# A change to a kernel

A Trainium2 kernel in raw Bass. Each change is traced through the code before it is run; then its result is given, and at the end why.

## The inputs

The reference program's inputs, by name, type and shape:

~~~text
x: float32 [16, 128, 256]
ctx_2048: float32 [16, 128, 256]
mask_Bx1xSxS_fk0: float32 [16, 1, 128, 128]
L0_attn_w_qkv: float32 [768, 256]
L0_attn_b_qkv: float32 [768]
L0_attn_w_out: float32 [256, 256]
L0_attn_b_out: float32 [256]
L0_xattn_Wq: float32 [256, 256]
L0_xattn_Wk: float32 [256, 256]
L0_xattn_Wv: float32 [256, 256]
L0_xattn_Wo: float32 [256, 256]
L0_xattn_gate: float32 [1, 32, 1, 1]
L0_ffn_w_gate: float32 [1024, 256]
L0_ffn_w_up: float32 [1024, 256]
L0_ffn_w_down: float32 [256, 1024]
L0_ffn_ln_weight: float32 [1024]
L1_attn_q_w: float32 [256, 256]
L1_attn_q_b: float32 [256]
L1_attn_k_w: float32 [256, 256]
L1_attn_k_b: float32 [256]
L1_attn_v_w: float32 [256, 256]
L1_attn_v_b: float32 [256]
L1_attn_o_w: float32 [256, 256]
L1_attn_o_b: float32 [256]
L1_xattn_ln_w: float32 [256]
L1_xattn_ln_b: float32 [256]
L1_xattn_wq: float32 [2048, 256]
L1_xattn_wq_scale: float32 []
L1_xattn_q_in_scale: float32 [256]
L1_xattn_wqx: float32 [2048, 256]
L1_xattn_wqx_scale: float32 []
L1_xattn_qx_in_scale: float32 [256]
L1_xattn_wk: float32 [1024, 256]
L1_xattn_wk_scale: float32 []
L1_xattn_k_in_scale: float32 [256]
L1_xattn_wv: float32 [1024, 256]
L1_xattn_wv_scale: float32 []
L1_xattn_v_in_scale: float32 [256]
L1_xattn_w_kv_x: float32 [2048, 256]
L1_xattn_qln_w: float32 [128]
L1_xattn_qln_b: float32 [128]
L1_xattn_kln_w: float32 [128]
L1_xattn_kln_b: float32 [128]
L1_xattn_qxln_w: float32 [128]
L1_xattn_qxln_b: float32 [128]
L1_xattn_kxln_w: float32 [128]
L1_xattn_kxln_b: float32 [128]
L1_xattn_wproj: float32 [256, 4096]
L1_xattn_proj_w_scale: float32 []
L1_xattn_proj_in_scale: float32 []
L1_xattn_proj_smooth: float32 [4096]
L1_ffn_gamma: float32 [256]
L1_ffn_W: float32 [256, 256]
L2_attn_q_w: float32 [256, 256]
L2_attn_q_b: float32 [256]
L2_attn_k_w: float32 [256, 256]
L2_attn_k_b: float32 [256]
L2_attn_v_w: float32 [256, 256]
L2_attn_v_b: float32 [256]
L2_attn_o_w: float32 [256, 256]
L2_attn_o_b: float32 [256]
L2_xattn_Wi: float32 [768, 16]
L2_xattn_bi: float32 [16]
L2_xattn_Wf: float32 [768, 16]
L2_xattn_bf: float32 [16]
L2_xattn_ln_scale: float32 [256]
L2_ffn_W1: float32 [512, 256]
L2_ffn_b1: float32 [512]
L2_ffn_W2: float32 [512, 512]
L2_ffn_b2: float32 [512]
L2_ffn_W3: float32 [256, 512]
L2_ffn_b3: float32 [256]
L3_attn_Wq: float32 [256, 256]
L3_attn_Wkv: float32 [256, 128]
L3_attn_Wo: float32 [256, 256]
L3_attn_W1: float32 [256, 64]
L3_attn_b1: float32 [64]
L3_attn_W2: float32 [64, 1]
L3_attn_b2: float32 [1]
L3_xattn_Wh: float32 [2, 128, 128]
L3_xattn_wg_w: float32 [256, 256]
L3_xattn_wo_w: float32 [256, 256]
L3_xattn_gn_gamma: float32 [256]
L3_xattn_gn_beta: float32 [256]
L3_ffn_Wr: float32 [256, 32]
L3_ffn_Wg: float32 [32, 256, 176]
L3_ffn_Wu: float32 [32, 256, 176]
L3_ffn_Wd: float32 [32, 176, 256]
L3_ffn_Wsg: float32 [256, 704]
L3_ffn_Wsu: float32 [256, 704]
L3_ffn_Wsd: float32 [704, 256]
L3_ffn_Wse: float32 [256, 1]
~~~

## The kernel

This version passes the check below. Parts that the changes do not touch are left out, as marked.

~~~python
from contextlib import ExitStack
import numpy as np
import concourse.bass as bass
from concourse import mybir
ALU = mybir.AluOpType
ACT = mybir.ActivationFunctionType
F32 = mybir.dt.float32
BF16 = mybir.dt.bfloat16
I32 = mybir.dt.int32
X = mybir.AxisListType.X
B, S, D = 16, 128, 256
C = D // 128
# ... lines 13 to 17 left out
        self.sem, self.per = sem, per
    def after(self, b, k=None):
        return b * self.per + (self.per if k is None else k)
class Steps:
    def __init__(self, eng, sem):
        self.eng, self.sem, self.n = eng, sem, 0
# ... lines 24 to 33 left out
        self.bank = [ctx.enter_context(nc.psum_tensor(f"bank{i}", [128, 512], F32)) for i in range(8)]
        sb = lambda name, shape, dt=F32: ctx.enter_context(nc.sbuf_tensor(name, shape, dt))
        self.x = sb("x_sb", [128, B, D])
        self.ident = sb("ident", [128, 128])
# ... lines 38 to 45 left out
        self.xnT = sb("xnT", [128, C, 128])
# ... lines 47 to 54 left out
class Phase:
    def __init__(self, kit, ctx, name):
        self.kit, self.ctx, self.name, self.nc = kit, ctx, name, kit.nc
# ... lines 58 to 61 left out
        at = 0
# ... lines 63 to 69 left out
    def sb(self, name, shape, dt=F32):
        return self.ctx.enter_context(self.nc.sbuf_tensor(f"{self.name}_{name}", shape, dt))
# ... lines 72 to 74 left out
    def batch_sem(self, name, per=1):
        return BatchSem(self.sem(name), per)
# ... lines 77 to 84 left out
        ph = Phase(kit, ctx, "load")
# ... lines 86 to 130 left out
def norm_vector(kit, dve, b, out, side=None):
# ... lines 132 to 135 left out
def turn_tensor(kit, pe, out, tile, n=C):
    for c in range(n):
        last = pe.transpose(out[:, c * 128:(c + 1) * 128], tile[:, c * 128:(c + 1) * 128], kit.ident[:, :])
# ... lines 139 to 145 left out
def project(kit, pe, out, xT, w):
    n = xT.shape[1]
    for k in range(n):
        last = pe.matmul(out, xT[:, k, :], w[:, k, :], start=(k == 0), stop=(k == n - 1))
    return last
# ... lines 151 to 159 left out
        self.kit = ph.kit
        self.kit.side = 1 - self.kit.side
        self.own, self.found, self.root = ph.sem("norm_own"), ph.sem("norm_found"), ph.sem("norm_root")
    def vector(self, dve):
        kit = self.kit
# ... lines 165 to 169 left out
        kit, rstd = self.kit, self.kit.rstd[:, B - 1:B]
# ... lines 171 to 179 left out
        kit = ph.kit
        self.kit, self.side = kit, 1 - kit.side
        self.meanvar, self.rstd = kit.moments[self.side], kit.roots[self.side]
        self.counted, self.found, self.root = ph.batch_sem("left_counted"), ph.sem("left_found"), ph.sem("left_root")
        self.normed = ph.sem("left_normed")
# ... lines 185 to 203 left out
class Weights:
# ... lines 205 to 207 left out
    def sb(self, name, shape, dt=F32):
        return self.group.ctx.enter_context(self.group.nc.sbuf_tensor(f"{self.name}_{name}", shape, dt))
# ... lines 210 to 230 left out
        self.wq, self.wqr, self.wk, self.wkr, self.wv, self.wo = (
            self.sb(n, [128, C, D]) for n in ("wq", "wqr", "wk", "wkr", "wv", "wo"))
# ... lines 233 to 259 left out
        self.wq, self.wk, self.wv, self.wo = (self.sb(n, [128, C, D]) for n in ("wq", "wk", "wv", "wo"))
        self.bcol, self.bv, self.bo = self.sb("bcol", [128, 2, C]), self.sb("bv", [128, D]), self.sb("bo", [128, D])
        self.mask = self.sb("mask", [128, 2, 4, 128])
# ... lines 263 to 293 left out
        self.mask, self.ln_scale = self.sb("mask", [128, 2, 128]), self.sb("ln_scale", [128, D])
# ... lines 295 to 322 left out
        self.wq, self.wqr, self.wk, self.wkr, self.wv, self.wo = (
            self.sb(n, [128, C, D]) for n in ("wq", "wqr", "wk", "wkr", "wv", "wo"))
        self.w1, self.b1, self.w2, self.b2 = self.sb("w1", [128, C, 128]), self.sb("b1", [128, 1]), self.sb("w2", [128, 1]), self.sb("b2", [128, 1])
        self.rope, self.mask, self.before = self.sb("rope", [128, 4, C, 128]), self.sb("mask", [128, 2, 128]), self.sb("before", [128, 128])
# ... lines 327 to 356 left out
def L0_attn(kit):
    nc, bank = kit.nc, kit.bank
    SCALE = float(D) ** -0.5
    AHEAD = 3
    with ExitStack() as ctx:
        ph = Phase(kit, ctx, "L0a")
        pre_norm, leaving, weights = Norm(ph), Leaving(ph), kit.weights["L0a"]
        w, wo, bcol, bv, bo = weights.w, weights.wo, weights.bcol, weights.bv, weights.bo
        xnT = [kit.xnT, ph.sb("xnT1", [128, C, 128])]
# ... lines 366 to 373 left out
        normed, turned, xT_ready = ph.batch_sem("normed"), ph.batch_sem("turned"), ph.batch_sem("xT_ready")
        qk_made, v_made = ph.batch_sem("qk_made"), ph.batch_sem("v_made")
        qk_ready, v_ready = ph.batch_sem("qk_ready"), ph.batch_sem("v_ready")
        scored, top_ready, p_ready = ph.batch_sem("scored"), ph.batch_sem("top_ready"), ph.batch_sem("p_ready")
# ... lines 378 to 380 left out
        oT_ready, y_made, biased = ph.batch_sem("oT_ready"), ph.batch_sem("y_made"), ph.batch_sem("biased")
# ... lines 382 to 461 left out
        def _(dve):
# ... lines 463 to 465 left out
            def turn(b, odd, at_b):
# ... lines 467 to 471 left out
                if scoring:
                    dve.wait_ge(scored.sem, scored.after(b + 1))
# ... lines 474 to 493 left out
                if here:
                    dve.wait_ge(y_made.sem, y_made.after(b))
# ... lines 496 to 505 left out
class Heads:
    SLOTS = 4
    def __init__(self, ph, H, sets=1, by_tanh=False):
        self.ph, self.kit, self.H, self.d, self.sets = ph, ph.kit, H, D // H, sets
        self.groups = H // 4
        self.headmask = ph.sb("headmask", [128, H])
        self.select = ph.sb("select", [128, H], BF16)
        self.qT = ph.sb("qT", [128, C, 128])
        self.kT = [ph.sb(f"kT{s}", [128, C, 128]) for s in range(sets)]
        self.kM = [ph.sb(f"kM{s}", [128, H, 128]) for s in range(sets)]
# ... lines 516 to 519 left out
        self.topT = ph.sb("topT", [128, sets, 128], BF16)
# ... lines 521 to 526 left out
        self.scored, self.top_found = ph.batch_sem("scored", n), ph.batch_sem("top_found", n)
        self.top_split = ph.batch_sem("top_split")
        self.top_turned, self.topT_ready = ph.batch_sem("top_turned"), ph.batch_sem("topT_ready")
        self.shifted, self.p_ready, self.mixed = ph.batch_sem("shifted", n), ph.batch_sem("p_ready", n), ph.batch_sem("mixed", n)
# ... lines 531 to 541 left out
    def select_vector(self, dve, step):
        ident, H = self.kit.ident, self.H
        step(dve.memset(self.parts[:, :, :], 0.0))
        step(dve.tensor_tensor(self.select[:, :], ident[:, 0:H], ident[:, H:2 * H], ALU.add))
        dve.tensor_tensor(self.select[:, :], self.select[:, :], ident[:, 2 * H:3 * H], ALU.add).then_inc(self.select_made, 1)
# ... lines 547 to 553 left out
    def tensor(self, pe, b, mask, mask_T, after_scores=None, after_shifts=None):
        H, kM, qT = self.H, self.kM, self.qT
        for s in range(self.sets):
            pe.wait_ge(self.k_masked.sem, self.k_masked.after(b, s + 1))
            pe.wait_ge(self.k_masked_pool.sem, self.k_masked_pool.after(b, s + 1))
            for g in range(self.groups):
# ... lines 560 to 564 left out
                pe.matmul(out, qT[:, c, :], kM[s][:, 4 * g:4 * g + 4, :],
                          start=not started, stop=True).then_inc(self.scored.sem, 1)
# ... lines 567 to 582 left out
        for n in range(self.sets * self.groups):
# ... lines 584 to 597 left out
            last.then_inc(self.shifted.sem, 1)
# ... lines 599 to 607 left out
    def scalar(self, act, b):
        act.wait_ge(self.top_turned.sem, self.top_turned.after(b))
        act.copy(self.topT[:, :, :], self.turn_bank[:, 0:self.sets * 64].bitcast(BF16)).then_inc(self.topT_ready.sem, 1)
        for n in range(self.sets * self.groups):
            act.wait_ge(self.shifted.sem, self.shifted.after(b, n + 1))
# ... lines 613 to 620 left out
        act.copy(self.oT[:, :, :], self.turn_bank[:, 0:D]).then_inc(self.oT_ready.sem, 1)
    def pool(self, pool, b, k_ready):
        for s in range(self.sets):
            pool.wait_ge(k_ready.sem, k_ready.after(b, s + 1))
            self.spread_keys(pool, s, 1).then_inc(self.k_masked_pool.sem, 1)
    def maxima_vector(self, dve, b, step):
        for n in range(self.sets * self.groups):
            s, g = divmod(n, self.groups)
            dve.wait_ge(self.scored.sem, self.scored.after(b, n + 1))
# ... lines 630 to 653 left out
    def normalize_vector(self, dve, b, step):
# ... lines 655 to 657 left out
        dve.tensor_tensor(self.o[:, :].rearrange("p (h e) -> p h e", h=self.H), mix,
                          self.inv[:, 0, :].unsqueeze(2).to_broadcast([128, self.H, self.d]),
# ... lines 660 to 689 left out
    return dve.tensor_tensor(kit.x[:, bass.ds(b, 1), :], kit.x[:, bass.ds(b, 1), :], y, ALU.add)
def row(ap):
    return ap.rearrange("(a n) -> a n", a=1)
def chunked(ap):
# ... lines 694 to 700 stand in the diff
        kit = ph.kit
        self.ph, self.kit = ph, kit
        self.headmask, self.rowselect = weights.headmask, weights.rowselect
        self.select = ph.sb("select", [128, self.SLOTS], BF16)
        self.qT = [ph.sb(f"qT{i}", [128, C, 128]) for i in range(self.SETS)]
        self.kT = ph.sb("kT", [128, C, 128])
        self.kM = [[ph.sb(f"kM{i}{s}", [128, C, self.SLOTS, 128]) for s in range(2)] for i in range(self.SETS)]
        self.v = [[ph.sb(f"v{i}{s}", [128, self.H, self.WIDE]) for s in range(2)] for i in range(self.SETS)]
        self.top, self.rest = ph.sb("top", [128, 2, self.H]), ph.sb("rest", [128, 2, self.H])
        self.parts, self.topT = ph.sb("parts", [128, self.ROUNDS, 128], BF16), ph.sb("topT", [128, self.ROUNDS, 128], BF16)
        self.P = ph.sb("P", [128, 2, self.ROWS, 512])
# ... lines 712 to 716 left out
        self.work_bank, self.raw_bank, self.out_bank = kit.bank[2:6], kit.bank[6], kit.bank[7]
        self.top_out = [kit.bank[s][:, 0:128].bitcast(BF16) for s in range(2)]
        self.y_out = self.out_bank[:, 0:D]
        self.scored, self.top_found, self.shifted, self.p_ready = (ph.batch_sem(n, 16) for n in ("scored", "top_found", "shifted", "p_ready"))
# ... lines 721 to 731 left out
            pool.memset(t[:, :, self.d:self.d + 1], 1.0).then_inc(self.made_once, 1)
        pool.memset(self.level[:, :], -1.0).then_inc(self.made_once, 1)
        pool.memset(self.parts[:, :, :], 0.0).then_inc(self.made_once, 1)
    def select_vector(self, dve):
# ... lines 736 to 777 stand in the diff
            pe.wait_ge(self.raw_ready.sem, self.raw_ready.after(b, i))
        for r in range(self.ROWS):
            pe.wait_ge(self.p_ready.sem, self.p_ready.after(b, 4 * i + r + 1))
            for j in range(self.SLOTS):
                last = pe.matmul(self.raw_bank[32 * j:32 * j + 32, r * 128:(r + 1) * 128], self.v[n][s][:, 16 * c + 4 * r + j, :],
                                 self.P[:, i % 2, r, j * 128:(j + 1) * 128], start=True, stop=True, tile_position=(0, 32 * j))
# ... lines 784 to 794 left out
    def exp_scalar(self, act, b, i):
        for r in range(self.ROWS):
            act.wait_ge(self.shifted.sem, self.shifted.after(b, 4 * i + r + 1))
            act.activation(self.P[:, i % 2, r, :], self.work_bank[r][:, :], ACT.Exp, bias=self.level[:, :]).then_inc(self.p_ready.sem, 1)
    def raw_scalar(self, act, b, i):
        act.wait_ge(self.mixed.sem, self.mixed.after(b, i + 1))
        act.copy(self.raw[:, i % 2, :], self.raw_bank[:, :]).then_inc(self.raw_ready.sem, 1)
    def topT_scalar(self, act, b, s):
        act.wait_ge(self.top_turned.sem, self.top_turned.after(b, s + 1))
        act.copy(self.topT[:, 2 * s:2 * s + 2, :], self.top_out[s]).then_inc(self.topT_ready.sem, 1)
    def maxima_vector(self, dve, b, i):
        s, c = divmod(i, C)
        for r in range(self.ROWS):
            dve.wait_ge(self.scored.sem, self.scored.after(b, 4 * i + r + 1))
            dve.tensor_reduce(self.top[:, s, 16 * c + 4 * r:16 * c + 4 * r + 4],
                              self.work_bank[r][:, :].rearrange("p (h k) -> p h k", h=4), X, ALU.max,
# ... lines 811 to 822 left out
    def normalize_vector(self, dve, b, i, gate, step):
# ... lines 824 to 826 left out
        inv = self.inv[:, :].rearrange("p (r j) -> p r j", r=self.ROWS)
# ... lines 828 to 832 left out
        last = dve.tensor_tensor(out.rearrange("p (r j e) -> p r j e", r=self.ROWS, j=self.SLOTS), m[:, :, :, 0:self.d],
                                 inv.unsqueeze(3).to_broadcast([128, self.ROWS, self.SLOTS, self.d]), ALU.mult)
# ... lines 835 to 847 left out
def L0_xattn(kit):
    nc, bank = kit.nc, kit.bank
    H = 32
    d = D // H
    with ExitStack() as ctx:
        ph = Phase(kit, ctx, "L0x")
        pre_norm, leaving, weights = Norm(ph), Leaving(ph), kit.weights["L0x"]
        at = QuadRows(ph, weights)
        SETS = at.SETS
        wq, wqr, wk, wkr, wv, wo = weights.wq, weights.wqr, weights.wk, weights.wkr, weights.wv, weights.wo
        rope, gate = weights.rope, weights.gate
        turned_part = ph.sb("part", [128, C, 128])
        ctxT = ph.sb("ctxT", [128, SETS, C, 128])
        mask = ph.sb("mask", [128, SETS, 2, 4, 128])
# ... lines 862 to 871 stand in the diff
            dram = kit.dram
            def load_context(b, n):
                sp.dma_start(ctxT[:, n:n + 1, :, :], dram["ctxT"][bass.ds(b, 1)].rearrange("a (k p) n -> p a k n", p=128)).then_inc(ctx_loaded.sem, 16)
            def load_mask(b, n):
                sp.dma_start(mask[:, n:n + 1, :, :, :], dram["maskrows"][bass.ds(b, 1)].rearrange("a p i c n -> p a i c n")).then_inc(mask_loaded.sem, 16)
            def replace(b, n):
                sp.wait_ge(ctx_loaded.sem, ctx_loaded.after(b + SETS - 1))
                sp.sem_inc(turns, 1)
                sp.wait_ge(v_made.sem, v_made.after(b))
                sp.sem_inc(turns, 1)
                load_context(b + SETS, n)
                sp.wait_ge(mask_loaded.sem, mask_loaded.after(b + SETS - 1))
                sp.sem_inc(turns, 1)
                sp.wait_ge(at.shifted.sem, at.shifted.after(b, 8))
                sp.sem_inc(turns, 1)
                load_mask(b + SETS, n)
            for b in range(SETS):
# ... lines 889 to 892 left out
            times = (B - SETS) // SETS
            with sp.Fori(0, times) as t:
                for i in range(SETS):
                    replace(t * SETS + i, i)
            for b in range(times * SETS, B - SETS):
                replace(b, b % SETS)
        @block.tensor
        def _(pe):
            weights.wait(pe)
            def turn(b, n, at_b):
                here, behind, ahead, entering = 0 <= at_b < B, 1 <= at_b <= B, 0 <= at_b + 1 < B, at_b + 2 < B
                here_n, ahead_n, enter_n, behind_n = n, (n + 1) % SETS, (n + 2) % SETS, (n + 2) % SETS
# ... lines 905 to 913 left out
                def shift_free(i, r):
                    if ahead:
                        pe.wait_ge(at.top_found.sem, at.top_found.after(b + 1, 4 * i + r + 1))
                    elif i >= 1:
# ... lines 918 to 920 left out
                def scores(i):
                    if i == 0:
                        pe.wait_ge(q_ready.sem, q_ready.after(b + 1))
                        pe.wait_ge(k_ready.sem, k_ready.after(b + 1))
                        pe.wait_ge(ck_ready.sem, ck_ready.after(b + 1))
                        pe.wait_ge(mask_loaded.sem, mask_loaded.after(b + 1))
                    at.scores_tensor(pe, ahead_n, i, mask[:, ahead_n, 0, :, :], score_free)
                def shifts(i):
                    if i % C == 0:
                        pe.wait_ge(at.topT_ready.sem, at.topT_ready.after(b, i // C + 1))
                    at.shifts_tensor(pe, here_n, i, mask[:, here_n, 1, :, :], shift_free)
# ... lines 932 to 935 left out
                if entering:
# ... lines 937 to 940 left out
                    elif ahead:
                        pe.wait_ge(kT_ready.sem, kT_ready.after(b + 1))
                    turn_tensor(kit, pe, bank[0], kit.xn)
                    project_T(pe, bank[0][:, D:2 * D], wk, ctxT[:, enter_n, :, :]).then_inc(turned.sem, 1)
                if behind:
                    at.mix_tensor(pe, b - 1, behind_n, 3)
                if here:
# ... lines 948 to 956 stand in the diff
                if here:
                    at.mix_tensor(pe, b, here_n, 0)
                if behind:
                    pe.wait_ge(at.o_part.sem, at.o_part.after(b - 1))
                    turn_tensor(kit, pe, at.out_bank, at.o).then_inc(at.o_turned.sem, 1)
                if here:
                    shifts(1)
                if entering:
                    pe.wait_ge(xT_ready.sem, xT_ready.after(b + 2))
                    pe.wait_ge(ck_ready.sem, ck_ready.after(b + 2))
                    project_T(pe, bank[0], wk, kit.xnT)
                    project_T(pe, bank[0][:, D:2 * D], wkr, kit.xnT).then_inc(k_made.sem, 1)
# ... lines 969 to 972 left out
                if behind:
                    pe.wait_ge(at.oT_ready.sem, at.oT_ready.after(b - 1))
                    project(kit, pe, at.y_out, at.oT, wo).then_inc(y_made.sem, 1)
                if here:
                    shifts(2)
                    if behind:
                        pe.wait_ge(y_read.sem, y_read.after(b - 1))
                    at.turn_raw_tensor(pe, b, 0)
# ... lines 981 to 987 stand in the diff
                if ahead:
                    scores(3)
                if here:
                    at.mix_tensor(pe, b, here_n, 2)
                if ahead:
                    if entering:
                        pe.wait_ge(kT_ready.sem, kT_ready.after(b + 2))
                    at.turn_top_tensor(pe, b + 1, 0)
                if here:
                    at.turn_raw_tensor(pe, b, 1)
# ... lines 998 to 1014 stand in the diff
                if at_b == -2:
                    pre_norm.scalar(act)
                    act.activation(gate[:, :], gate[:, :], ACT.Tanh).then_inc(gated, 1)
                if behind:
# ... lines 1019 to 1022 left out
                    at.exp_scalar(act, b, 0)
                if entering:
                    for j in range(at.SLOTS):
                        last = act.activation(at.kM[enter_n][1][:, :, j, :], bank[0][:, D:2 * D].rearrange("p (c n) -> p c n", c=C),
                                              ACT.Copy, scale=at.headmask[:, j:j + 1])
# ... lines 1028 to 1033 stand in the diff
                    act.copy(at.oT[:, :, :], at.out_bank[:, 0:D]).then_inc(at.oT_ready.sem, 1)
                if here:
                    at.exp_scalar(act, b, 1)
                    at.raw_scalar(act, b, 1)
                    at.exp_scalar(act, b, 2)
                    at.raw_scalar(act, b, 2)
                if ahead:
                    at.topT_scalar(act, b + 1, 0)
                if here:
                    at.exp_scalar(act, b, 3)
# ... lines 1044 to 1052 stand in the diff
            at.constants_pool(pool)
        @block.vector
        def _(dve):
            dve.sem_inc(normed.sem, 1)
# ... lines 1057 to 1062 left out
            def rotate(b, psum, made, rows, out, ready):
                part = turned_part[:, :, :]
                dve.wait_ge(made.sem, made.after(b))
                step(dve.tensor_tensor(part, psum[:, D:2 * D], rope[:, rows + 1, :, :], ALU.mult))
                step(dve.tensor_tensor(out[:, :, :], psum[:, 0:D], rope[:, rows, :, :], ALU.mult))
                dve.tensor_tensor(out[:, :, :], out[:, :, :], part, ALU.add).then_inc(ready.sem, 1)
                dve.wait_ge(ready.sem, ready.after(b))
            def spread_keys(b, n):
                for c in range(C):
                    last = dve.tensor_tensor(at.kM[n][0][:, c, :, :], at.kT[:, c, :].unsqueeze(1).to_broadcast([128, at.SLOTS, 128]),
                                             at.headmask[:, :].unsqueeze(2).to_broadcast([128, at.SLOTS, 128]), ALU.mult)
                last.then_inc(k_ready.sem, 1)
            def turn(b, n, at_b):
                here, behind, ahead, entering = 0 <= at_b < B, 1 <= at_b <= B, 0 <= at_b + 1 < B, at_b + 2 < B
                enter_n = (n + 2) % SETS
# ... lines 1078 to 1080 left out
                if at_b + 3 < B:
                    dve.wait_ge(turned.sem, turned.after(b + 2))
# ... lines 1083 to 1101 left out
                if behind:
                    dve.wait_ge(y_made.sem, y_made.after(b - 1))
                    add_residual(kit, dve, b - 1, at.y_out).then_inc(y_read.sem, 1)
                if behind and at_b != B:
                    dve.wait_ge(y_read.sem, y_read.after(b - 1))
# ... lines 1107 to 1120 left out
class RowHeads:
    ROWS, SLOTS, WIDE = 4, 4, 32
    MADE = 3
    def __init__(self, ph, weights):
        kit = ph.kit
        self.ph, self.kit, self.H, self.d = ph, kit, 16, 16
        self.headmask, self.rowselect = weights.headmask, weights.rowselect
        self.select = ph.sb("select", [128, self.SLOTS], BF16)
        self.qT = [ph.sb(f"qT{i}", [128, C, 128]) for i in range(2)]
        self.kM = [ph.sb(f"kM{i}", [128, C, 2, 128]) for i in range(2)]
        self.v = [ph.sb(f"v{i}", [128, self.H, self.WIDE]) for i in range(2)]
        self.top, self.rest = ph.sb("top", [128, self.H]), ph.sb("rest", [128, self.H])
        self.parts, self.topT = ph.sb("parts", [128, 128], BF16), ph.sb("topT", [128, 128], BF16)
# ... lines 1134 to 1137 left out
        self.turn_bank, self.qk_bank, self.work_bank = kit.bank[0], kit.bank[1], kit.bank[2:6]
# ... lines 1139 to 1142 left out
        self.heads_ready, self.v_ready = ph.batch_sem("heads_ready"), ph.batch_sem("v_ready")
        self.scored, self.top_found = ph.batch_sem("scored", 4), ph.batch_sem("top_found", 4)
        self.top_split, self.top_turned, self.topT_ready = (ph.batch_sem(n) for n in ("top_split", "top_turned", "topT_ready"))
        self.shifted, self.p_ready = ph.batch_sem("shifted", 4), ph.batch_sem("p_ready", 4)
# ... lines 1147 to 1156 left out
    def select_vector(self, dve):
        dve.tensor_copy(self.select[:, :], self.rowselect[:, :]).then_inc(self.made_once, 1)
    def rows_of(self, r):
        return slice(32 * r, 32 * r + 32)
    def head(self, r, j):
        return 8 * (j // 2) + 2 * r + j % 2
    def mask_tensor(self, pe, mask):
        pe.sem_inc(self.masking, 1)
        for c in range(4):
            for r in range(self.ROWS):
                rows = self.rows_of(r)
                pe.matmul(self.work_bank[r][32 * c:32 * c + 32, :], self.kit.identb[rows, rows],
                          mask[rows, c, :].unsqueeze(1).to_broadcast([32, 4, 128]), start=True, stop=False,
                          tile_position=(32 * r, 32 * c))
    def scores_tensor(self, pe, b, odd, mask):
        qT, kM = self.qT[odd], self.kM[odd]
        pe.wait_ge(self.heads_ready.sem, self.heads_ready.after(b))
        mask(pe)
        for c in range(C):
            for r in range(self.ROWS):
                rows = self.rows_of(r)
                last = pe.matmul(self.work_bank[r][:, c * 256:(c + 1) * 256], qT[rows, c, :], kM[rows, c, :, :],
                                 start=False, stop=(c == C - 1))
                if c == C - 1:
                    last.then_inc(self.scored.sem, 1)
    def shifts_tensor(self, pe, b, odd, mask_T):
        qT, kM = self.qT[odd], self.kM[odd]
        pe.wait_ge(self.topT_ready.sem, self.topT_ready.after(b))
        mask_T(pe)
        for j in range(self.SLOTS):
            for r in range(self.ROWS):
                rows = self.rows_of(r)
                pe.matmul(self.work_bank[r][:, j * 128:(j + 1) * 128], kM[rows, j // 2, j % 2, :], qT[rows, j // 2, :],
                          start=False, stop=False)
        for j in range(self.SLOTS):
            for r in range(self.ROWS):
                rows = self.rows_of(r)
                last = pe.matmul(self.work_bank[r][:, j * 128:(j + 1) * 128], self.select[rows, j:j + 1].to_broadcast([32, 128]),
                                 self.topT[rows, :], start=False, stop=(j == self.SLOTS - 1))
                if j == self.SLOTS - 1:
                    last.then_inc(self.shifted.sem, 1)
# ... lines 1198 to 1207 left out
    def turn_raw_tensor(self, pe, b):
        turn_tensor(self.kit, pe, self.out_bank, self.raw, self.ROWS).then_inc(self.raw_turned.sem, 1)
    def leave_tensor(self, pe, b, wo, y_made):
# ... lines 1211 to 1213 left out
        project(self.kit, pe, self.y_out, self.oT, wo).then_inc(y_made.sem, 1)
    def exp_scalar(self, act, b):
        for r in range(self.ROWS):
            act.wait_ge(self.shifted.sem, self.shifted.after(b, r + 1))
            act.activation(self.P[:, r, :], self.work_bank[r][:, :], ACT.Exp).then_inc(self.p_ready.sem, 1)
    def raw_scalar(self, act, b):
        act.wait_ge(self.mixed.sem, self.mixed.after(b))
        act.copy(self.raw[:, :], self.raw_bank[:, :]).then_inc(self.raw_ready.sem, 1)
    def topT_scalar(self, act, b):
        act.wait_ge(self.top_turned.sem, self.top_turned.after(b))
        act.copy(self.topT[:, :], self.top_out).then_inc(self.topT_ready.sem, 1)
    def maxima_vector(self, dve, b, step):
        for r in range(self.ROWS):
            dve.wait_ge(self.scored.sem, self.scored.after(b, r + 1))
# ... lines 1228 to 1259 left out
def masked_attention(kit, name, prefix, swap, meanwhile=None):
    nc, bank = kit.nc, kit.bank
    H = 16
    d = D // H
    SCALE = float(d) ** -0.5
    with ExitStack() as ctx:
        ph = Phase(kit, ctx, name)
        pre_norm, leaving = Norm(ph), Leaving(ph)
        weights = kit.weights[name] if name in kit.weights else MaskedWeights(ph, name, prefix, swap)
        at = RowHeads(ph, weights)
        wq, wk, wv, wo = weights.wq, weights.wk, weights.wv, weights.wo
        bcol, bv, bo, mask = weights.bcol, weights.bv, weights.bo, weights.mask
        maskb = ph.sb("maskb", [128, 2, 4, 128], BF16)
        dve_own, made_once = ph.sem("dve_own"), ph.sem("made_once")
        (normed, turned, xT_ready, qk_made, v_made, y_made, y_read, biased) = (
            ph.batch_sem(n) for n in ("normed", "turned", "xT_ready", "qk_made", "v_made", "y_made", "y_read", "biased"))
# ... lines 1276 to 1404 left out
class L1xWeights:
    D_HEAD, NH, G = 128, 16, 8
# ... lines 1407 to 1412 left out
        self.kit, self.ctx = kit, ExitStack()
        ph = Phase(kit, self.ctx, "L1w")
# ... lines 1415 to 1430 left out
        at = 0
# ... lines 1432 to 1451 left out
    def spread_smooth(self, sp):
        rows = self.kit.nc.dram_tensor("L1w_smooth_dram", [2 * self.NH * self.D_HEAD], F32, kind="Internal").ap()
# ... lines 1454 to 1493 left out
    kit.L1x_weights = weights = L1xWeights(kit)
# ... lines 1495 to 1500 left out
        last = pe.transpose(out[:, c * 128:(c + 1) * 128], tile[:, c * 128:(c + 1) * 128], kit.identb[:, :])
# ... lines 1502 to 1531 left out
def L0_ffn(kit):
    nc, bank = kit.nc, kit.bank
# ... lines 1534 to 1536 left out
    with ExitStack() as ctx:
        ph = Phase(kit, ctx, "L0f")
# ... lines 1539 to 1541 left out
        q, qT = ph.sb("q", [128, D], BF16), ph.sb("qT", [128, C, 128], BF16)
# ... lines 1543 to 1549 left out
        q_ready, q_turned, qT_ready = ph.batch_sem("q_ready"), ph.batch_sem("q_turned"), ph.batch_sem("qT_ready")
# ... lines 1551 to 1553 left out
        hq_ready, hq_turned, hqT_ready, y_made = ph.batch_sem("hq_ready"), ph.batch_sem("hq_turned"), ph.batch_sem("hqT_ready"), ph.batch_sem("y_made")
# ... lines 1555 to 1677 left out
def L1_ffn(kit):
    nc, bank = kit.nc, kit.bank
    EPS, RMS_EPS = 1e-5, 1e-6
    with ExitStack() as ctx:
        ph = Phase(kit, ctx, "L1f")
# ... lines 1683 to 1686 left out
        q, qT = ph.sb("q", [128, D], BF16), ph.sb("qT", [128, C, 128], BF16)
        peak, scale = ph.sb("peak", [128, 2]), ph.sb("scale", [128, 1])
        dve_own, weights_ready, squares, roots = (ph.sem(n) for n in ("dve_own", "weights_ready", "squares", "roots"))
        q_ready, q_turned, qT_ready, y_made = ph.batch_sem("q_ready"), ph.batch_sem("q_turned"), ph.batch_sem("qT_ready"), ph.batch_sem("y_made")
# ... lines 1691 to 1753 left out
def L2_ffn(kit):
    nc, bank = kit.nc, kit.bank
    F = 512
    FC = F // 128
    with ExitStack() as ctx:
        ph = Phase(kit, ctx, "L2f")
# ... lines 1760 to 1764 left out
        normed, turned, xT_ready = ph.batch_sem("normed"), ph.batch_sem("turned"), ph.batch_sem("xT_ready")
        h1_made, h1_ready, h2_made, h2_ready, y_made = (ph.batch_sem(n) for n in ("h1_made", "h1_ready", "h2_made", "h2_ready", "y_made"))
# ... lines 1767 to 1848 left out
def L2_xattn(kit):
    nc, bank = kit.nc, kit.bank
    H = 16
    d = D // H
    G = H // 4
    EPS = 1e-6
    with ExitStack() as ctx:
        ph = Phase(kit, ctx, "L2x")
# ... lines 1857 to 1859 left out
        mask, ln_scale = weights.mask, weights.ln_scale
        select, maskb = ph.sb("select", [128, H], BF16), ph.sb("maskb", [128, 2, 128], BF16)
        ctxT, v, v1 = ph.sb("ctxT", [128, 2, C, 128]), ph.sb("v", [128, 2, D]), ph.sb("v1", [128, 2, H, d + 1])
        qT, kM = ph.sb("qT", [128, 2, C, 128]), ph.sb("kM", [128, 2, H, 128])
# ... lines 1864 to 1874 left out
            ph.batch_sem(n) for n in ("normed", "turned", "xT_ready", "gates_made", "fabs_ready", "soft_ready", "m_ready",
                                   "expm_ready", "gates_ready", "cols_turned", "cols_ready", "k_ready", "k_ready_pool",
                                   "used", "var_ready", "root_ready", "v_ready"))
        exponents, dec_ready, scored, weighed, mixed = (ph.batch_sem(n, G) for n in ("exponents", "dec_ready", "scored", "weighed", "mixed"))
# ... lines 1879 to 1883 left out
                sp.dma_start(ctxT[:, odd, :, :], dram["ctxT"][bass.ds(b, 1)].rearrange("a (k p) n -> p (a k) n", p=128)).then_inc(batch_loaded.sem, 16)
# ... lines 1885 to 1903 left out
        def _(pe):
# ... lines 1905 to 1926 left out
            def score(b, odd, g):
                gbank, sbank = bank[2 + g % 2], bank[4 + g % 2]
                if g >= 2:
                    pe.wait_ge(weighed.sem, weighed.after(b, g - 1))
                pe.matmul(gbank[:, :], kit.identb[:, :], maskb[:, 1, :].unsqueeze(1).to_broadcast([128, 4, 128]),
                          start=True, stop=False)
                pe.matmul(gbank[:, :], parts[:, 0, :], select[:, 4 * g:4 * g + 4].unsqueeze(2).to_broadcast([128, 4, 128]),
                          start=False, stop=False)
                for j in range(4):
                    last = pe.matmul(gbank[:, j * 128:(j + 1) * 128], select[:, 4 * g + j:4 * g + j + 1].to_broadcast([128, 128]),
                                     parts[:, 1, :], start=False, stop=(j == 3))
                last.then_inc(exponents.sem, 1)
                if g == 0:
                    pe.wait_ge(k_ready.sem, k_ready.after(b))
                    pe.wait_ge(k_ready_pool.sem, k_ready_pool.after(b))
                for j in range(4):
                    h = 4 * g + j
                    last = pe.matmul(sbank[:, j * 128:(j + 1) * 128], kM[:, odd, h, :], qT[:, odd, h * C // H, :],
                                     start=True, stop=True)
                last.then_inc(scored.sem, 1)
# ... lines 1947 to 2130 left out
def L3_attn(kit):
    nc, bank = kit.nc, kit.bank
    H = 16
    d = D // H
    KEEP = S // 2
    with ExitStack() as ctx:
        ph = Phase(kit, ctx, "L3a")
        pre_norm, leaving, weights = Norm(ph), Leaving(ph), kit.weights["L3a"]
        at = RowHeads(ph, weights)
        at.v_out = at.turn_bank[:, 0:D]
        wq, wqr, wk, wkr, wv, wo = weights.wq, weights.wqr, weights.wk, weights.wkr, weights.wv, weights.wo
        w1, b1, w2, b2, rope = weights.w1, weights.b1, weights.w2, weights.b2, weights.rope
        mask, before = weights.mask, weights.before
# ... lines 2144 to 2152 left out
            ph.batch_sem(n) for n in ("normed", "turned", "xT_ready", "q_made", "k_made", "v_made", "y_made", "y_read",
                                   "q_ready", "kT_ready", "hidden_made", "hidden_ready",
                                   "imp_spread", "imp_read", "icol_ready", "gate_ready", "mask_ready"))
# ... lines 2156 to 2308 left out
def L3_xattn(kit):
    nc, bank = kit.nc, kit.bank
    H = 2
    GN_EPS = 0.001
    with ExitStack() as ctx:
        ph = Phase(kit, ctx, "L3x")
# ... lines 2315 to 2318 left out
        qT, kT, ctxT = ph.sb("qT", [128, 2, H, 128]), ph.sb("kT", [128, 2, H, 128]), ph.sb("ctxT", [128, 2, C, 128])
        dve_own, zeroed, summed, finished = (ph.sem(n) for n in ("dve_own", "zeroed", "summed", "finished"))
        batch_loaded, used = ph.batch_sem("batch_loaded", 16), ph.batch_sem("used")
        normed, turned, xT_ready, qk_made, q_ready, k_ready = (ph.batch_sem(n) for n in ("normed", "turned", "xT_ready", "qk_made", "q_ready", "k_ready"))
# ... lines 2323 to 2416 left out
            mix.batch_sem(n) for n in ("normed", "turned", "xT_ready", "v_made", "v_ready", "o_made", "gate_made",
                                    "gate_ready", "var_ready", "root_ready", "y_ready", "y_turned", "yT_ready", "out_made"))
# ... lines 2419 to 2517 left out
def L1_xattn(kit):
    nc, bank = kit.nc, kit.bank
# ... lines 2520 to 2529 left out
    with ExitStack() as ctx:
        ph = Phase(kit, ctx, "L1x")
        pre_norm, leaving = Norm(ph), Leaving(ph)
        turns = ph.sem("turns")
        ahead = kit.L1x_weights
# ... lines 2535 to 2539 left out
        xqT, ctxT = ph.sb("xqT", [128, 4, C, 128]), ph.sb("ctxT", [128, C, 128])
# ... lines 2541 to 2554 left out
        v_made, v_ready = ph.batch_sem("v_made", 4), ph.batch_sem("v_ready", 4)
        scored, top_found, p_ready, p_turned, pT_ready, mixed, inv_ready, o_read, cat_ready, cat_turned, catT_ready = (
            ph.batch_sem(n, MG) for n in ("scored", "top_found", "p_ready", "p_turned", "pT_ready", "mixed", "inv_ready", "o_read",
                                          "cat_ready", "cat_turned", "catT_ready"))
        y_made, y_read = ph.batch_sem("y_made"), ph.batch_sem("y_read")
# ... lines 2560 to 2570 left out
        def _(pe):
# ... lines 2572 to 2591 left out
            def batch(b, last_batch=False):
# ... lines 2593 to 2599 left out
                def score(m):
                    pe.wait_ge(hatT_ready.sem, hatT_ready.after(b, 2 * NH // 4 + 1 + m // 2))
                    if m >= 2:
                        pe.wait_ge(p_ready.sem, p_ready.after(b, m - 1))
                    for j, q, k, _ in heads(m):
                        last = pe.matmul(made_bank[m % 2][:, j * 128:(j + 1) * 128], hatT[:, q, :], hatT[:, k, :], start=True, stop=True)
                    last.then_inc(scored.sem, 1)
# ... lines 2607 to 2899 left out
def L3_ffn(kit, out):
    nc, bank, dram = kit.nc, kit.bank, kit.dram
# ... lines 2902 to 2908 left out
    with ExitStack() as ctx:
        ph = Phase(kit, ctx, "L3f")
# ... lines 2911 to 2919 left out
        SLOTS = GROUPS - 1
# ... lines 2921 to 2934 left out
            earlier = r.sb("earlier", [128, 128])
# ... lines 2936 to 2943 left out
                r.batch_sem(n) for n in ("normed", "turned", "xT_ready", "logits_made", "top_ready", "raw_ready", "gate_raw",
                                      "chosen_ready", "counted", "send_ready", "sent"))
# ... lines 2946 to 3135 left out
        with ExitStack() as inner:
# ... lines 3137 to 3146 left out
            downed, y_read = m.batch_sem("downed"), m.batch_sem("y_read")
# ... lines 3148 to 3287 left out
def thrice(a):
    n = a.shape[-1] if a.ndim > 1 else 1
    rows = a.reshape(16, n)
# ... lines 3291 to 3297 left out
def constants():
    out = {"c_ident": np.eye(128, dtype=np.float32)}
    for H in (16, 32):
        channel = np.arange(D)
        mask = (channel[:, None] // (D // H) == np.arange(H)[None, :]).astype(np.float32)
        mask = mask.reshape(C, 128, C, H // C)
# ... lines 3304 to 3329 left out
def layout(inputs):
# ... lines 3331 to 3352 left out
    ctx, mask = arrays.pop("ctx_2048"), arrays.pop("mask_Bx1xSxS_fk0")[:, 0]
# ... lines 3354 to 3368 left out
~~~

## The check

Each version is built for the chip and then run in the instruction-level simulator with its race detector on. The run must end, and the outputs must be finite and agree with the reference within bounds. A version can fail by a data race, a semaphore race, a deadlock, NaN or inf, wrong values, a read of memory that it has not written, or a refusal by the build. The simulator fills memory that was never written with NaN and refuses most reads of bytes that still belong to an earlier tile.

## Change 1, to the kernel above

~~~diff
--- before.py
+++ after.py
@@ -694,7 +694,6 @@
     return ap.rearrange("(k p) n -> p k n", p=128)
 class QuadRows:
     ROWS, SLOTS, WIDE, ROUNDS, H, d = 4, 4, 32, 4, 32, 8
-    PAIRS = ((0, 1, 2, 3),)
     SETS = 3
     MADE = 2 * SETS + 2
     def __init__(self, ph, weights):
@@ -736,42 +735,49 @@
         dve.tensor_copy(self.select[:, :], self.rowselect[:, :]).then_inc(self.made_once, 1)
     def rows_of(self, r):
         return slice(32 * r, 32 * r + 32)
-    def mask_tensor(self, pe, mask, some):
+    def mask_tensor(self, pe, mask, r):
         pe.sem_inc(self.masking, 1)
+        rows = self.rows_of(r)
         for c in range(4):
-            for r in some:
-                rows = self.rows_of(r)
-                pe.matmul(self.work_bank[r][32 * c:32 * c + 32, :], self.kit.ident[rows, rows],
-                          mask[rows, c, :].unsqueeze(1).to_broadcast([32, 4, 128]), start=True, stop=False,
-                          tile_position=(32 * r, 32 * c))
+            pe.matmul(self.work_bank[r][32 * c:32 * c + 32, :], self.kit.ident[rows, rows],
+                      mask[rows, c, :].unsqueeze(1).to_broadcast([32, 4, 128]), start=True, stop=False,
+                      tile_position=(32 * r, 32 * c))
     def scores_tensor(self, pe, n, i, mask, wait_free):
         s, c = divmod(i, C)
-        for some in self.PAIRS:
-            wait_free(i, some[-1])
-            if s == 0:
-                self.mask_tensor(pe, mask, some)
-            for r in some:
-                rows = self.rows_of(r)
-                pe.matmul(self.work_bank[r][:, :], self.qT[n][rows, c, :], self.kM[n][s][rows, c, :, :],
-                          start=(s == 1), stop=True).then_inc(self.scored.sem, 1)
+        if s == 0:
+            for r in range(self.ROWS):
+                wait_free(i, r)
+                self.mask_tensor(pe, mask, r)
+        for r in range(self.ROWS):
+            rows = self.rows_of(r)
+            if s == 1:
+                wait_free(i, r)
+            pe.matmul(self.work_bank[r][:, :], self.qT[n][rows, c, :], self.kM[n][s][rows, c, :, :],
+                      start=(s == 1), stop=True).then_inc(self.scored.sem, 1)
     def shifts_tensor(self, pe, n, i, mask_T, wait_free):
         s, c = divmod(i, C)
-        for some in self.PAIRS:
-            wait_free(i, some[-1])
-            if s == 0:
-                self.mask_tensor(pe, mask_T, some)
-            for j in range(self.SLOTS):
-                for r in some:
-                    rows = self.rows_of(r)
-                    pe.matmul(self.work_bank[r][:, j * 128:(j + 1) * 128], self.kM[n][s][rows, c, j, :], self.qT[n][rows, c, :],
-                              start=(s == 1 and j == 0), stop=False)
-            for j in range(self.SLOTS):
-                for r in some:
-                    rows = self.rows_of(r)
-                    last = pe.matmul(self.work_bank[r][:, j * 128:(j + 1) * 128], self.select[rows, j:j + 1].to_broadcast([32, 128]),
-                                     self.topT[rows, i, :], start=False, stop=(j == self.SLOTS - 1))
-                    if j == self.SLOTS - 1:
-                        last.then_inc(self.shifted.sem, 1)
+        if s == 0:
+            for r in range(self.ROWS):
+                wait_free(i, r)
+                self.mask_tensor(pe, mask_T, r)
+        def score(r, j):
+            rows = self.rows_of(r)
+            if s == 1 and j == 0:
+                wait_free(i, r)
+            pe.matmul(self.work_bank[r][:, j * 128:(j + 1) * 128], self.kM[n][s][rows, c, j, :], self.qT[n][rows, c, :],
+                      start=(s == 1 and j == 0), stop=False)
+        def shift(r, j):
+            rows = self.rows_of(r)
+            last = pe.matmul(self.work_bank[r][:, j * 128:(j + 1) * 128], self.select[rows, j:j + 1].to_broadcast([32, 128]),
+                             self.topT[rows, i, :], start=False, stop=(j == self.SLOTS - 1))
+            if j == self.SLOTS - 1:
+                last.then_inc(self.shifted.sem, 1)
+        for j in range(self.SLOTS):
+            for r in range(self.ROWS):
+                score(r, j)
+        for j in range(self.SLOTS):
+            for r in range(self.ROWS):
+                shift(r, j)
     def mix_tensor(self, pe, b, n, i):
         s, c = divmod(i, C)
         if i >= 1:
@@ -862,10 +868,10 @@
         ctx_loaded, mask_loaded = ph.batch_sem("ctx_loaded", 16), ph.batch_sem("mask_loaded", 16)
         dve_own, gated = ph.sem("dve_own"), ph.sem("gated")
         turns = ph.sem("turns")
-        (normed, turned, xT_ready, q_made, k_made, v_made, y_made, q_ready, kT_ready, k_ready, ck_ready, y_read) = (
-            ph.batch_sem(n) for n in ("normed", "turned", "xT_ready", "q_made", "k_made", "v_made", "y_made",
+        (normed, turned, xT_ready, q_made, k_made, y_made, q_ready, kT_ready, k_ready, ck_ready, y_read) = (
+            ph.batch_sem(n) for n in ("normed", "turned", "xT_ready", "q_made", "k_made", "y_made",
                                       "q_ready", "kT_ready", "k_ready", "ck_ready", "y_read"))
-        v_ready = ph.batch_sem("v_ready", 2)
+        v_made, v_ready = ph.batch_sem("v_made", 2), ph.batch_sem("v_ready", 2)
         block = ctx.enter_context(nc.Block())
         @block.sync
         def _(sp):
@@ -948,9 +954,10 @@
                     shifts(0)
                 if behind:
                     at.turn_raw_tensor(pe, b - 1, 3)
-                if here:
-                    if ahead:
-                        pe.wait_ge(v_ready.sem, v_ready.after(b + 1))
+                if ahead:
+                    pe.wait_ge(v_ready.sem, v_ready.after(b + 1, 1))
+                    project(kit, pe, bank[1][:, D:2 * D], ctxT[:, ahead_n, :, :], wv).then_inc(v_made.sem, 1)
+                if here:
                     at.turn_top_tensor(pe, b, 1)
                 if ahead:
                     scores(1)
@@ -981,7 +988,7 @@
                 if entering:
                     if here:
                         pe.wait_ge(at.topT_ready.sem, at.topT_ready.after(b, 2))
-                    elif ahead:
+                    if ahead:
                         pe.wait_ge(v_ready.sem, v_ready.after(b + 1))
                     project_T(pe, bank[1], wq, kit.xnT)
                     project_T(pe, bank[1][:, D:2 * D], wqr, kit.xnT).then_inc(q_made.sem, 1)
@@ -998,17 +1005,19 @@
                     shifts(3)
                 if entering:
                     pe.wait_ge(q_ready.sem, q_ready.after(b + 2))
-                    project(kit, pe, bank[1][:, 0:D], kit.xnT, wv)
-                    project(kit, pe, bank[1][:, D:2 * D], ctxT[:, enter_n, :, :], wv).then_inc(v_made.sem, 1)
+                    project(kit, pe, bank[1][:, 0:D], kit.xnT, wv).then_inc(v_made.sem, 1)
                 if here:
                     at.turn_raw_tensor(pe, b, 2)
             ring_of_three(pe, turn)
         @block.scalar
         def _(act):
             weights.wait(act)
+            def values(b, n, s):
+                act.wait_ge(v_made.sem, v_made.after(b, s + 1))
+                act.copy(at.v[n][s][:, :, 0:d], bank[1][:, s * D:(s + 1) * D].rearrange("p (h e) -> p h e", h=H)).then_inc(v_ready.sem, 1)
             def turn(b, n, at_b):
                 here, behind, ahead, entering = 0 <= at_b < B, 1 <= at_b <= B, 0 <= at_b + 1 < B, at_b + 2 < B
-                enter_n = (n + 2) % SETS
+                ahead_n, enter_n = (n + 1) % SETS, (n + 2) % SETS
                 if entering:
                     act.wait_ge(turned.sem, turned.after(b + 2))
                     act.copy(kit.xnT[:, :, :], bank[0][:, 0:D]).then_inc(xT_ready.sem, 1)
@@ -1028,6 +1037,9 @@
                     last.then_inc(ck_ready.sem, 1)
                 if here:
                     at.topT_scalar(act, b, 1)
+                if ahead:
+                    values(b + 1, ahead_n, 1)
+                if here:
                     at.raw_scalar(act, b, 0)
                 if behind:
                     act.wait_ge(at.o_turned.sem, at.o_turned.after(b - 1))
@@ -1044,9 +1056,7 @@
                 if entering:
                     if at_b == -2:
                         act.wait_ge(at.made_once, at.MADE + 1)
-                    act.wait_ge(v_made.sem, v_made.after(b + 2))
-                    for s in range(2):
-                        act.copy(at.v[enter_n][s][:, :, 0:d], bank[1][:, s * D:(s + 1) * D].rearrange("p (h e) -> p h e", h=H)).then_inc(v_ready.sem, 1)
+                    values(b + 2, enter_n, 0)
             ring_of_three(act, turn)
         @block.gpsimd
         def _(pool):
~~~

### Trace

1. The hunks, in order.
 - `PAIRS` is deleted from `QuadRows`.
 - `mask_tensor` takes one `r`, so `masking` is incremented once per row.
 - `scores_tensor` and `shifts_tensor` call `wait_free(i, r)` per row. They touch `work_bank` (banks 2 to 5), `scored` and `shifted`.
 - `v_made` goes from one to two increments per batch.
 - The context half of the values moves on PE from the end of turn b (batch b+2) to turn b+1, into `bank[1][:, D:2 * D]`. The wait before `turn_top_tensor(pe, b, 1)` becomes `v_ready.after(b + 1, 1)`.
 - The wait before `wq` turns from `elif ahead` into `if ahead`.
 - ACT gets `values(b, n, s)`, called for (b+1, 1) after `topT_scalar(act, b, 1)` and for (b+2, 0) at the turn's end.

2. Row waits in `scores_tensor`. For s=0, `wait_free(i, r)` precedes `mask_tensor` of row r, the first write of bank 2+r. The later score matmul has `start=False` on the same bank. For s=1, the wait stands directly before the only matmul, `start=True`. Could row 0 start while row 3 is still being read? It can, but row 0 writes only bank 2 and row 3's reader holds bank 5. The PSUM rule keeps engines apart by bank × quadrant, so these do not collide. The body of `score_free` is left out; it was already called with (i, 3).

3. `shifts_tensor`, s=1: `score(r, 0)` waits, then writes with `start=True`. The Trainium skill's PSUM page says such a matmul clears the whole bank's written bits in the quadrants it writes, so j=1..3 with `start=False` overwrite their columns, and `shift` then adds. For s=0, the mask covers all 512 columns in all four quadrants with `start=True`, and everything after adds. Sums are as before. The printed `shift_free` gives `top_found.after(b + 1, 4 * i + r + 1)`: row r waits for row r's maximum, the right bank.

4. Early release of row 0: ACT's exp of (i, 0) writes `P[:, i % 2, 0, :]` after `shifted`. Its previous reader is the mix of i-2, issued earlier on PE, and MATMULs complete in program order. `maxima_vector` writes disjoint slices of `top` per row. Row tiles: mask, score and shift for row r all use row group r and bank 2+r, so two row tiles never share a bank here.

5. `masking`: four increments per masked call. Scores and shifts each mask at i=0 and 1, giving 4 × 4 × 16 = 256 in all, where it was 64. `top_found` already reaches 16 × 16 = 256, so the size is not new. No printed line waits on `masking`; unprinted lines cannot settle more.

6. Counts of `v_made` and `v_ready`.
 - at_b=-2: PE projects xnT, `v_made`=1. ACT `values(0, 0)` waits `after(0, 1)`=1 and makes `v_ready`=1.
 - at_b=-1: PE waits `v_ready.after(0, 1)`=1, projects the context, `v_made`=2. ACT `values(0, 1)` waits 2, `v_ready`=2. PE waits `v_ready.after(0)`=2 before `wq`; later `v_made`=3 and ACT waits `after(1, 1)`=3.
 - b=5: `v_ready` 13 is awaited, `v_made`=14, ACT waits 14.
 - at_b=14: the context of batch 15, `v_made`=32, ACT waits `after(15, 2)`=32.
 Each semaphore has one incrementing engine, in the order of the waits.

7. Is bank 1 clear at each write? In a middle turn, PE first waits `v_ready.after(b + 1, 1)`, so ACT has read the first half. PE writes the upper half, then `turn_top_tensor(pe, b, 1)` writes columns 0:128. Could ACT read the upper half during those transposes, the same bank? `topT_scalar(act, b, 1)` stands first on ACT and waits `top_turned.after(b, 2)`, then `values(b + 1, ahead_n, 1)`. ACT's read of the new values therefore follows the transposes. At at_b=-1 there is no turn_top, and no conflict.

8. Next writer: `wq` waits `topT_ready.after(b, 2)` and now also `v_ready.after(b + 1)`, both ACT reads. DVE reads q after `q_made`; PE's `q_ready.after(b + 2)` precedes the xnT values. At at_b=-2, `ahead` is false and bank 1 has had no value read in this phase.

9. Last turns. At at_b=14 nothing enters, so nothing waits `v_ready`=32. At at_b=15, `turn_top_tensor(pe, 15, 1)` overwrites bank 1, and `mix_tensor` of i=2 reads `v[0][1]`. Is ACT's `values(15, 1)` ordered before them? PE's `shifts(0)` at 15 waits `topT_ready.after(15, 1)`, which ACT raises in turn 14 by `topT_scalar(act, b + 1, 0)`, after `values(15, 1)` on the same queue. The skill calls ScalarE strict FIFO, with updates on completion; the existing `last.then_inc(ck_ready.sem, 1)` after a loop of activations rests on the same thing. That closes both accesses.

10. Overwriting `v`: `values(b + 1, ahead_n, 1)` writes the set of batch b-2. Its last readers are the mixes i=2 and i=3; `mix_tensor(pe, b - 1, behind_n, 3)` puts i=3 of b-2 in turn b-1. PE's project for b+1 is issued in turn b after that, and ACT waits for its `v_made`. MATMULs complete in order, so the reads are done. The memset ones column is awaited by `at.made_once` at at_b=-2, before any value copy.

11. `ctxT`: SP's `v_made.after(b)` is now 2b+2, the context project itself, which is the last reader of that set. `load_context(b + SETS, n)` cannot overtake it. The reload for b+3 is first needed in turn b+1, while the release comes in turn b-1, and `shifted` of batch b-1 is also reached in turn b-1. Could SP stall PE? Nothing awaited by SP there needs the new load. The context of b+1 was already consumed as keys in turn b-1, behind a wait in left-out lines.

12. Deadlock: PE's context project waits on ACT's last copy of the previous turn, whose inputs are earlier PE work. ACT's `values(b + 1, 1)` precedes `raw_scalar(act, b, 0)`; it needs only PE work issued before `turn_top_tensor`, which `topT_scalar` already requires. No cycle appears. `kit.xnT` is still read by PE before the next `turned`, so its rewrite is ordered.

13. Names and operands: `ahead_n` is defined in both PE and ACT, `d` and `H` are in scope, and `values` copies fp32 PSUM to SBUF on ACT, which is legal. No new memory is allocated.

14. Weighing: no fault was found. The riskiest new access is ACT's read of `bank[1][:, D:2 * D]` beside PE's top transposes; ACT's preceding `top_turned` wait closes it. The tail without a direct `v_ready` wait closes through `topT_ready`. Remaining doubt lies in unprinted `score_free` and any unseen user of `masking`. The forecast is a pass.

Verdict before the run: it passes the check (chance of passing: 86 in 100).

### Result

The version passed the check. It also gave the right result on a Trainium2 chip.

## Why change 1 passed

A near version failed with a data race:

~~~text
PsumBankConflict: PSUM bank conflict (core 0): Activation READ(bank1) and the earlier PE WRITE(bank1) both use PSUM bank 1, partitions 0-31, and nothing orders them: the earlier instruction is PE instruction #498 and engine Activation is only synchronized with PE instructions through #496.
Prior Instruction I-1205 :  PE Matmult out=[dt.float32@bank1_set+256:[[512, 128], [1, 256]]] in=[dt.float32@L0x_wv_set+256:[[512, 128], [1, 256]], dt.float32@L0x_ctxT_set+384:[[768, 128], [1, 128]]] start_tensor_calc=False stop_tensor_calc=True tile_size=(128, 128) tile_position=(0, 0)  update:S[L0x_v_made]++1
[cut]
~~~

From that version to this one:

~~~diff
--- before.py
+++ after.py
@@ -955,11 +955,9 @@
                 if behind:
                     at.turn_raw_tensor(pe, b - 1, 3)
-                if here:
-                    if ahead:
-                        pe.wait_ge(v_ready.sem, v_ready.after(b + 1, 1))
-                    at.turn_top_tensor(pe, b, 1)
                 if ahead:
                     pe.wait_ge(v_ready.sem, v_ready.after(b + 1, 1))
                     project(kit, pe, bank[1][:, D:2 * D], ctxT[:, ahead_n, :, :], wv).then_inc(v_made.sem, 1)
+                if here:
+                    at.turn_top_tensor(pe, b, 1)
                 if ahead:
                     scores(1)
~~~

At this point of a middle turn, before `wq` and the `kit.xnT` values are written there, bank 1 takes two unrelated things. PE transposes the maxima into columns 0:128 with `at.turn_top_tensor(pe, b, 1)` and projects the context values into `bank[1][:, D:2 * D]`. ACT reads both.

The order on PE decides it. Here the project is issued before the transposes. `topT_scalar(act, b, 1)` waits for `top_turned`, so both writes are complete when ACT reads `top_out[1]`. `values(b + 1, ahead_n, 1)` follows that copy on ACT. PE's next writer, `wq`, waits for `topT_ready.after(b, 2)` and `v_ready.after(b + 1)`.

The near version transposed first. Its second wait on `v_ready.after(b + 1, 1)` repeated one already met, so nothing held the project back from ACT's read. The message names the prior write: the `wv`/`ctxT` matmul at `bank1_set+256`, PE #498, with ACT synchronized only through #496. The project has two matmuls, so #496 is likely the last transpose, and the unnamed READ is likely the copy from `top_out[1]`. Disjoint columns do not help. The rule comes from the message, and the Trainium skill's PSUM page agrees: two engines may not use one bank and quadrant at once. The near version was not run on a chip.

The trace in hindsight. Step 7 decided it: the project comes before the transposes on PE, and `topT_scalar` comes before `values` on ACT. It asked about ACT reading the values during the transposes. The reverse pair, ACT's read of the maxima during the project, which the near version likely hit, it covered only through the PE order it stated. Step 8 closed the next writer, and step 9 the tail.



Step 2 left the body of `score_free` open, step 5 left unseen users of `masking` open, step 8 took the q rotation from unprinted calls, and step 11 relied on a left-out wait for the context keys. The pass shows no fault reported from these in the run.

To carry over. When a PE write is moved into a turn where another result shares its PSUM bank, check that it is issued before the PE instruction whose semaphore lets another engine read that bank, or that it waits for that read. Disjoint columns of the bank are not enough.
